# A change to a kernel

A Trainium2 kernel in raw Bass. Each change is traced through the code before it is run; then its result is given, and at the end why.

## The kernel

This version passes the check below. Parts that the changes do not touch are left out, as marked.

~~~python
from contextlib import ExitStack
import concourse.bass as bass
from concourse import mybir
F32 = mybir.dt.float32
F32R = mybir.dt.float32r
I32 = mybir.dt.int32
ALU = mybir.AluOpType
ACT = mybir.ActivationFunctionType
AX_X = mybir.AxisListType.X
P = 128
BANK = 512
EPS = 1e-5
DMA_INC = 16
HALF_LOWEST = -3.0e38
PAD_FROM = 96
STRIP = 32
# ... lines 17 to 20 left out
        self.model = self.model_t * P
        self.ctx_t = ctx_t.shape[1]
        self.toks = ctx_t.shape[2]
        self.batches, self.keys = mask.shape
        self.heads = w_proj.shape[0]
        self.dim = w_proj.shape[2] * P
        self.dim_t = self.dim // P
        self.row = self.heads * self.keys
        self.half = self.row // 2
# ... lines 30 to 35 left out
        self.rest = self.keys - self.main
        self.rest_toks = self.batches * self.rest
        self.rest_rows = self.heads * self.rest
        self.key_t = -(-self.row // P)
        self.per_batch = self.tiles // self.batches
# ... lines 41 to 44 left out
def build(nc, x_tiles, x_rows, ctx_t, wk, wq_t, wv, wo, mask, gamma, beta, out):
    s = Shapes(x_tiles, ctx_t, wk, wo, mask)
    T, H, USES = s.tiles, s.heads, 2 * s.heads
    W_RING, XT_RING, X_RING, OUT_RING = 3, 2, 3, 3
# ... lines 49 to 51 left out
    FREE_VW = 3
    FULL_PROJ, FULL_OUT = 3, 2
    RESTS_OF_VECTOR = (USES - 1,)
    STRIPS = P // STRIP
    NPAIRS = T // 2
    A11, A12, A22, S1, S2, S3, S4 = range(7)
    T1, T2, T4, T3 = range(4)
    PRODUCTS, SPLITS, COMBINED = 7, 4, 5
    KT = s.model_t // 2
    T_ORDER = (T1, T3, T2, T4)
    T_STEPS = {T1: 3, T3: 5, T2: 6, T4: 8}
    T_PARTS = [(n, b) for b in range(s.batches) for n in T_ORDER]
    t_no = {part: n + 1 for n, part in enumerate(T_PARTS)}
    assert CHUNK == 2 and s.per_batch % 2 == 0
    with ExitStack() as stack:
        def sb(name, shape, dt=F32):
            return stack.enter_context(nc.sbuf_tensor(name, shape, dt))
        def sem(name):
            return stack.enter_context(nc.semaphore(name))
# ... lines 71 to 85 left out
        with ExitStack() as late:
            def lt(name, shape, dt=F32):
                return late.enter_context(nc.sbuf_tensor(name, shape, dt))
# ... lines 89 to 98 left out
        with ExitStack() as raw:
            w_proj_sb = [raw.enter_context(nc.sbuf_tensor(f"w_proj{n}", [P, s.dim_t, s.ctx_t, P], F32))
                         for n in range(W_RING)]
            w_out_sb = [raw.enter_context(nc.sbuf_tensor(f"w_out{n}", [P, s.model_t, s.dim_t, P], F32))
# ... lines 103 to 108 left out
        rest = [sb(f"rest{n}", [P, 2, s.toks]) for n in range(2)]
# ... lines 110 to 114 left out
        w_proj_hi, wo_lo_odd, t_sb = [], [], []
        def vw_and_proj(name, n):
            with ExitStack() as early:
                early.enter_context(nc.sbuf_tensor(f"vw_first{n}", [P, FREE_VW, s.batches, s.model], F32R))
                w_proj_hi.append(early.enter_context(nc.sbuf_tensor(f"w_proj_hi{n}", [P, s.dim_t, s.ctx_t, P], F32R)))
            with ExitStack() as early:
                early.enter_context(nc.sbuf_tensor(f"vw_taken{n}", [P, FREE_VW, s.batches, s.model], F32R))
                if n == 0:
                    t_sb.extend(early.enter_context(nc.sbuf_tensor(f"t_sb{b}", [P, KT, s.kept_half], F32))
                                for b in range(s.batches + 1))
                else:
                    wo_lo_odd.append(early.enter_context(nc.sbuf_tensor("wo_lo_odd", [P, s.model_t, s.dim_t, P], F32R)))
            return sb(name, [P, s.key_t, s.batches, s.model], F32R)
        vw_hi = vw_and_proj("vw_hi", 0)
        vw_lo = vw_and_proj("vw_lo", 1)
        with ExitStack() as spare:
            first_keys = spare.enter_context(nc.sbuf_tensor("first_keys", [P, s.dim_t, s.toks], F32))
        xt_in = [sb(f"xt_in{n}", [P, CHUNK, s.model]) for n in range(XT_RING)]
        t_hi0 = sb("t_hi0", [P, 3, KT, s.kept_half], F32R)
        sb("gap11", [P, 3 * KT * (s.half - s.kept_half)])
        t_lo0 = sb("t_lo0", [P, 3, KT, s.kept_half], F32R)
        sb("gap12", [P, 3 * KT * (s.half - s.kept_half)])
# ... lines 137 to 145 stand in the diff
        neg_max = [sb(f"neg_max{n}", [P, H]) for n in range(2)]
        sums = [sb(f"sums{n}", [P, H]) for n in range(2)]
        inv_sums = sb("inv_sums", [P, H])
        stats = sb("stats", [P, 1, 6])
# ... lines 150 to 152 left out
        with ExitStack() as early:
            def et(name, shape, dt=F32):
                return early.enter_context(nc.sbuf_tensor(name, shape, dt))
            w_out_hi = [et("w_out_hi0", [P, s.model_t, s.dim_t, P], F32R), w_out_hi1]
            with ExitStack() as parts:
                second_keys = parts.enter_context(nc.sbuf_tensor("second_keys", [P, s.kept_row], F32))
            wo_lo_late = et("wo_lo_late", [P, s.model_t, s.dim_t, P], F32R)
            v_rest = [et(f"v_rest{n}", [P, s.dim_t, STRIP]) for n in range(2)]
            ctx_turned = et("ctx_turned", [P, s.ctx_t, s.toks])
            rest_rows = et("rest_rows", [P, s.batches, s.model])
# ... lines 163 to 180 left out
        pairs = [stack.enter_context(nc.psum_tensor(f"pair{n}", [P, 2, 512], F32)) for n in range(4)]
# ... lines 182 to 190 left out
        HALF_HEADS = s.heads // 2
        slots_a = bank_a[:, 0:HALF_HEADS * s.slot].rearrange("p (h k) -> p h k", k=s.slot)
        scores_a, kept_a = slots_a[:, :, 0:s.keys], slots_a[:, :, 0:s.kept]
        ps_vw, ps_strips = pairs[2][:, 0, 0:s.model], pairs[2][:, 1, 0:P]
        sum_z, sum_w = pairs[1][:, :, 0:s.kept_half], pairs[3][:, :, 0:s.kept_half]
# ... lines 196 to 203 left out
        ld_rest = [sem(f"ld_rest{n}") for n in range(2)]
# ... lines 205 to 209 left out
        act_ctx_hi, act_p_hi, act_o_hi = sem("act_ctx_hi"), sem("act_p_hi"), sem("act_o_hi")
        act_kv_hi, act_a_hi, act_strip, act_vw_hi = sem("act_kv_hi"), sem("act_a_hi"), sem("act_strip"), sem("act_vw_hi")
# ... lines 212 to 215 left out
        dve_mask, dve_ctx_lo, dve_o_lo = sem("dve_mask"), sem("dve_ctx_lo"), sem("dve_o_lo")
        dve_kv_lo, dve_rest = sem("dve_kv_lo"), sem("dve_rest")
        dve_a_lo, dve_vw_lo = sem("dve_a_lo"), sem("dve_vw_lo")
        dve_max, dve_inv, dve_prob = sem("dve_max"), sem("dve_inv"), sem("dve_prob")
        dve_pt_lo, dve_resid, dve_stats, dve_mv = sem("dve_pt_lo"), sem("dve_resid"), sem("dve_stats"), sem("dve_mv")
        dve_ve, dve_rows, dve_t, dve_t_lo = sem("dve_ve"), sem("dve_rows"), sem("dve_t"), sem("dve_t_lo")
        dve_comb, dve_half_max = sem("dve_comb"), sem("dve_half_max")
        dve_rel, dve_first_keys, dve_last_key = sem("dve_rel"), sem("dve_first_keys"), sem("dve_last_key")
        dve_centred, dve_pad, dve_last = sem("dve_centred"), sem("dve_pad"), sem("dve_last")
        pool_const, pool_p_lo = sem("pool_const"), sem("pool_p_lo")
        pool_rstd, pool_out = sem("pool_rstd"), sem("pool_out")
        pool_sum, pool_xo_lo = sem("pool_sum"), sem("pool_xo_lo")
        pool_o_lo, pool_v_rest, pool_turned = sem("pool_o_lo"), sem("pool_v_rest"), sem("pool_turned")
# ... lines 229 to 237 left out
        def first(pair, u):
# ... lines 239 to 265 left out
        def half_cols(w, half):
            return w[:, 2 * half:2 * half + 2, :, :]
# ... lines 268 to 280 left out
        def split_before(u):
            return sum(not whole_out(v) for v in range(u))
        def rests_before(u, of_vector):
            return 2 * sum(not whole_out(v) and by_vector(v) == of_vector for v in range(u))
        def by_vector(u):
            return u < H or u in RESTS_OF_VECTOR
        def values(u, k, low):
            at = low * s.toks + s.rest
# ... lines 289 to 296 left out
        def place(h, b):
            return h ^ b
        def values_lo(u):
            return wo_lo_even if (u - H) % 2 == 0 else wo_lo_odd[0] if u < H + 5 else wo_lo_late
# ... lines 301 to 313 left out
            return nth_product(p, 4 if p < 2 else 5)
        def use_w_out(u):
            return use(u - (W_RING if u % W_RING == 0 else 0), W_RING)
# ... lines 317 to 323 stand in the diff
                    (y, hi[1][1], lo[1][1], ALU.add), (w, y, z, ALU.subtract),
# ... lines 325 to 331 stand in the diff
            return range(T_STEPS[T_ORDER[at - 1]] if at else 0, T_STEPS[n])
        def t_done(n, b):
            ahead = [part for part in T_PARTS if t_no[part] <= t_no[n, b]]
            return sum(len(steps_of(m)) for m, _ in ahead)
        def batch_of(p):
            return 2 * p // s.per_batch
        kv_scale = [float(s.dim) ** -0.5] * H + [1.0] * H
        block = stack.enter_context(nc.Block())
        @block.sync
        def _(sp):
            xt_v = x_tiles.rearrange("t p k q -> p t (k q)")
            x_v = x_rows.rearrange("(t p) n -> p t n", p=P)
            def load_xt(c):
                if c < XT_RING:
                    sp.wait_ge(dve_first_keys, 2)
                else:
                    sp.wait_ge(act_xo_hi, SPLITS * (c - XT_RING + 1))
                    sp.wait_ge(pool_sum, 4 * (c - XT_RING + 1))
                    sp.wait_ge(pool_xo_lo, SPLITS * (c - XT_RING + 1))
                sp.dma_start(xt_in[c % XT_RING][:, :, :], xt_v[:, CHUNK * c:CHUNK * (c + 1), :])\
                  .then_inc(ld_xt[c % XT_RING], DMA_INC)
            def load_x(c):
                if c >= X_RING:
                    sp.wait_ge(dve_resid, CHUNK * (c - X_RING + 1))
                sp.dma_start(x_in[c % X_RING][:, :, :], x_v[:, CHUNK * c:CHUNK * (c + 1), :])\
                  .then_inc(ld_x[c % X_RING], DMA_INC)
            def load_w_proj(u):
                src = (wk, wv)[u // H][u % H]
                if u >= W_RING:
                    sp.wait_ge(pe_proj, 2 * (u - W_RING + 1))
                if u == 0:
                    for m in range(1, s.dim_t, 2):
                        sp.dma_start(tile_cols(w_proj_sb[0], m), tile_cols(src, m)).then_inc(ld_first[m], DMA_INC)
                elif u == 1:
                    for m in range(1, s.dim_t, 2):
                        sp.dma_start(tile_cols(w_proj_sb[1], m), tile_cols(src, m)).then_inc(ld_second[m], DMA_INC)
                else:
                    sp.dma_start(w_proj_sb[u % W_RING][:, :, :, :], src).then_inc(ld_w_proj[u % W_RING], DMA_INC)
            def load_w_out(u):
                src = (wq_t, wo)[u // H][u % H]
                if u >= W_RING:
                    sp.wait_ge(pe_outp, 2 * (u - W_RING + 1))
                if u == 0:
                    for half in range(2):
                        sp.dma_start(half_cols(w_out_sb[0], half), half_cols(src, half)).then_inc(ld_third[half], DMA_INC)
                else:
# ... lines 378 to 389 stand in the diff
                if u + 1 < USES:
                    load_w_proj(u + 1)
                if u == 1:
                    sp.wait_ge(pe_proj, 1)
                load_w_out(u)
                if u >= H + W_RING:
                    move_strips(u - H - W_RING)
                if u == H:
                    sp.dma_start(gamma_sb[:, :], gamma.partition_broadcast(P)).then_inc(ld_gamma, DMA_INC)
                    sp.dma_start(beta_sb[:, :], beta.partition_broadcast(P)).then_inc(ld_beta, DMA_INC)
                if H + 2 <= u < H + 2 + XT_RING:
                    load_xt(u - H - 2)
            for h in range(H - W_RING, H):
                move_strips(h)
            sp.wait_ge(pe_outp, 2 * USES)
            for c in range(X_RING):
                load_x(c)
            for i in range(T + OUT_RING):
# ... lines 408 to 412 left out
                if t == LAST:
                    sp.wait_ge(dve_last, 2)
                    sp.dma_start(out[t * P:(t + 1) * P, 0:COLS], out_sb[t % OUT_RING][:, 0:COLS])\
                      .then_inc(stored[t % OUT_RING], DMA_INC)
                elif t >= 0:
                    sp.wait_ge(pool_out, t + 1)
                    if t == LAST - 1:
                        sp.wait_ge(dve_last, 1)
                    sp.dma_start(out[t * P:(t + 1) * P, :], out_sb[t % OUT_RING][:, :])\
                      .then_inc(stored[t % OUT_RING], DMA_INC)
            for n in range(OUT_RING):
                sp.wait_ge(stored[n], DMA_INC * len(range(n, T, OUT_RING)))
            sp.wait_ge(stored_last, DMA_INC)
        @block.tensor
        def _(pe):
# ... lines 428 to 472 left out
            def out_product_full(u):
# ... lines 474 to 477 left out
                for m in range(s.model_t):
                    half = m // 2
                    if u == 0 and m % 2 == 0:
                        pe.wait_ge(ld_third[half], DMA_INC)
                    elif m == 0:
                        pe.wait_ge(ld_w_out[u % W_RING], use_w_out(u))
                    if u > 0 and m % 2 == 0:
                        pe.wait_ge(dve_a_lo, 2 * (u - 1) + half + 1)
# ... lines 486 to 488 left out
            def out_product(u):
                wait_kv(u, 1)
                for m in range(s.model_t):
                    half = m // 2
                    if m % 2 == 0:
                        pe.wait_ge(act_o_hi, 2 * split_before(u) + half + 1)
                        pe.wait_ge(dve_o_lo, rests_before(u, True) + half + 1)
                        pe.wait_ge(dve_a_lo, 2 * (u - 1) + half + 1)
                    mm = short_product(ps_outp[half], m % 2, w_out_hi[u % 2], w_out_lo[u % W_RING],
                                       kv_split(u), m, s.dim_t)
                    if m % 2:
                        mm.then_inc(pe_outp, 1)
            def value_product(u):
                h = u - H
                hi, lo = wide(w_out_hi[u % 2]), wide(values_lo(u))
                wait_kv(u, 1)
                if h == 0:
                    pe.wait_ge(dve_a_lo, 2 * H)
                else:
                    pe.wait_ge(dve_vw_lo, 2 * h)
# ... lines 509 to 516 stand in the diff
                                       stop=(k == s.dim_t - 1 and n == len(passes) - 1))
                mm.then_inc(pe_outp, 1)
            def value_strips(u):
                h, w = u - H, wide(w_out_sb[u % W_RING])
                pe.wait_ge(pool_v_rest, h + 1)
                pe.wait_ge(ld_w_out[u % W_RING], use_w_out(u))
                if h == 0:
                    pe.wait_ge(dve_a_lo, 2 * H)
                else:
                    pe.wait_ge(act_strip, h)
                for k in range(s.dim_t):
                    for g in range(STRIPS):
                        mm = pe.matmul(ps_strips[g * STRIP:(g + 1) * STRIP, :], v_rest[u % 2][:, k, :],
                                       w[:, k, g * P:(g + 1) * P], start=(k == 0), stop=(k == s.dim_t - 1))
# ... lines 531 to 541 left out
            def open_bank_a():
                taken = HALF_HEADS * s.slot
                pe.wait_ge(act_t_hi, len(T_PARTS))
                pe.wait_ge(dve_t_lo, len(T_PARTS))
# ... lines 546 to 569 left out
            def last_products(p):
# ... lines 571 to 575 left out
                product(p, kept_heads(bank_b[:, 0:s.kept_half]), A22, t_at(t_hi, a_hi, T4, b), t_at(t_lo, a_lo, T4, b), False)
            def transpose_prob(i):
# ... lines 578 to 580 left out
                else:
                    pe.wait_ge(dve_vw_lo, 2 * H)
                    pe.wait_ge(act_strip, H)
                for j in range(s.key_t - 1):
                    pe.transpose(ps_pt[:, j // 4, (j % 4) * P:(j % 4 + 1) * P], mains_of(prob[i % 2][:, :])[:, j, :],
                                 identity[:, :])
                j = s.key_t - 1
                mm = pe.transpose(ps_pt[0:s.rest_rows, j // 4, (j % 4) * P:(j % 4 + 1) * P],
                                  prob_rest[i % 2][:, :], identity[:, :])
# ... lines 590 to 595 stand in the diff
                hi, lo = pt_hi[i % 2], pt_lo[i % 2]
                passes = [(hi, vw_hi), (hi, vw_lo), (lo, vw_hi)]
                for j in range(s.key_t):
                    for n, (ps, v) in enumerate(passes):
                        mm = pe.matmul(ps_out[:, i % 2, 0:s.model], ps[:, j, :], v[:, j, b, :],
                                       start=(j == 0 and n == 0),
                                       stop=(j == s.key_t - 1 and n == len(passes) - 1))
                mm.then_inc(pe_out, 1)
            def last_out_rows():
                b = LAST // s.per_batch
# ... lines 606 to 608 left out
                passes = [(hi, vw_hi), (hi, vw_lo), (lo, vw_hi)]
# ... lines 610 to 618 left out
            pe.wait_ge(ld_ctx, DMA_INC)
            project_full(0)
            for u in range(USES):
# ... lines 622 to 631 left out
                elif u < USES - 1:
# ... lines 633 to 641 left out
            product_s3(0)
            last_products(0)
            first_products(1)
            product_on_a(1)
# ... lines 646 to 652 stand in the diff
                a = 2 * p
                first_products(p)
                transpose_prob(a - 2)
                out_rows(a - 3)
# ... lines 657 to 667 left out
        def _(act):
            for w, ld, to in ((wk[0], ld_first, w_proj_sb[0]), (wk[1], ld_second, w_proj_sb[1])):
                for m in range(0, s.dim_t, 2):
                    act.dma_start(tile_cols(to, m), tile_cols(w, m)).then_inc(ld[m], DMA_INC)
            act.dma_start(mask_sb[:, :], mask.rearrange("b k -> (b k)").partition_broadcast(P)).then_inc(ld_mask, DMA_INC)
            def round_rel():
                act.wait_ge(dve_rel, 1)
                act.activation(rel_split[:, :, 0:s.kept_toks], ctx_rel[:, :, :], ACT.Copy).then_inc(act_ctx_hi, 1)
            def round_w_proj(u):
                act.wait_ge(ld_w_proj[u % W_RING], use_w_proj(u))
                if u >= FULL_PROJ + 2:
                    act.wait_ge(pe_proj, 2 * (u - 1))
                for half in range(2):
                    act.activation(half_cols(w_proj_hi[u % 2], half), half_cols(w_proj_sb[u % W_RING], half),
                                   ACT.Copy).then_inc(act_p_hi, 1)
            def round_w_out(u):
                act.wait_ge(ld_w_out[u % W_RING], use_w_out(u))
                if u > FULL_OUT:
                    act.wait_ge(pe_outp, 2 * (u - 1))
                for half in range(2):
                    act.activation(half_cols(w_out_hi[u % 2], half), half_cols(w_out_sb[u % W_RING], half),
                                   ACT.Copy).then_inc(act_o_hi, 1)
            def round_kv(u):
                if u >= 2:
                    act.wait_ge(pe_outp, 2 * (u - 1))
                to = first_keys if u == 0 else kv_full[u] if whole_out(u) else kv_split(u)
                toks = s.toks if u == 0 else toks_of(u)
                for half in range(2):
                    act.wait_ge(pe_proj, 2 * u + half + 1)
                    act.activation(to[:, 2 * half:2 * half + 2, 0:toks], whole_proj(u, half),
                                   ACT.Copy, scale=kv_scale[u]).then_inc(act_kv_hi, 1)
            def take_out_product(u, half):
                act.wait_ge(pe_outp, 2 * u + half + 1)
                act.activation(head_cols(a_hi, half, u), by_batch(first(ps_outp[half], u)), ACT.Copy).then_inc(act_a_hi, 1)
            def split_vw(h):
                act.wait_ge(pe_outp, main_done(h))
# ... lines 704 to 725 stand in the diff
                    act.wait_ge(dve_rows, s.batches)
                else:
                    act.wait_ge(act_exp_a, p)
                act.activation(scores_a, mask_bias[:, batch_of(p), :].rearrange("p (h k) -> p h k", k=s.keys),
                               ACT.Copy).then_inc(act_seed, 1)
            def exps_first(p):
                i = 2 * p
                act.wait_ge(dve_half_max, p + 1)
                for h in range(H):
# ... lines 735 to 739 left out
                    at = h % HALF_HEADS * s.keys
# ... lines 741 to 752 left out
            def round_t(n, b):
                act.wait_ge(dve_t, t_done(n, b))
                act.activation(t_at(t_hi, a_hi, n, b), t_sum(n, b), ACT.Copy).then_inc(act_t_hi, 1)
            def round_blocks(p):
                c = p
                act.wait_ge(ld_xt[c % XT_RING], use(c, XT_RING))
                if p >= 2:
                    act.wait_ge(pe_prod, PRODUCTS * (p - 1))
                elif p == 1:
                    act.wait_ge(pe_outp, 2 * (USES - 2))
                else:
                    act.wait_ge(pe_proj, 2 * (USES - 1))
                act.activation(xo_hi[p % 2][:, A11:A12 + 1, :, :],
                               xt_in[c % XT_RING][:, 0, :].rearrange("p (b k q) -> p b k q", b=2, q=P),
                               ACT.Copy).then_inc(act_xo_hi, 1)
                act.activation(xo_hi[p % 2][:, A22, :, :], block_of(c, 1, 1), ACT.Copy).then_inc(act_xo_hi, 1)
            def round_sums(p):
                act.wait_ge(pool_sum, 4 * p + 2)
                act.activation(xo_hi[p % 2][:, S1:S2 + 1, :, :], x_sum[:, 0:2, :, :], ACT.Copy).then_inc(act_xo_hi, 1)
                act.wait_ge(pool_sum, 4 * p + 4)
                act.activation(xo_hi[p % 2][:, S3:S4 + 1, :, :], x_sum[:, 2:4, :, :], ACT.Copy).then_inc(act_xo_hi, 1)
            def copy_s1(p):
# ... lines 775 to 777 left out
                act.activation(kept_heads(s1[:, :]), kept_a, ACT.Copy).then_inc(act_s1, 1)
            def split_pt(i):
# ... lines 780 to 782 left out
                act.activation(pt_hi[i % 2][:, :, :], pt_blocks, ACT.Copy).then_inc(act_pt_hi, 1)
            def scale(i):
# ... lines 785 to 787 left out
                act.activation(c, c, ACT.Copy, scale=rstd[i % 2][:, 0:1]).then_inc(act_scaled, 1)
            def scale_first_half(i):
# ... lines 790 to 792 left out
                act.activation(c, c, ACT.Copy, scale=rstd[i % 2][:, 0:1]).then_inc(act_scaled, 1)
            def last_x():
# ... lines 795 to 798 left out
                act.activation(last_ab, halves_of(x_in[c % X_RING][:, LAST % CHUNK, :]), ACT.Copy).then_inc(act_x, 1)
            round_rel()
            round_kv(0)
            for u in range(USES):
                if u + 1 < USES and u >= H:
                    round_w_out(u + 1)
                if u + 1 < USES:
# ... lines 806 to 836 stand in the diff
            exps_second(0)
            split_pt(0)
            round_blocks(2)
# ... lines 840 to 845 stand in the diff
                copy_s1(p)
                split_pt(a - 2)
                if p > 2:
                    scale(a - 4)
                if p + 1 < NPAIRS:
                    round_blocks(p + 1)
                    round_sums(p + 1)
# ... lines 853 to 865 left out
            act.dma_start(out[LAST * P:T * P, COLS:s.model], out_sb[LAST % OUT_RING][:, COLS:s.model])\
               .then_inc(stored_last, DMA_INC)
        @block.vector
        def _(dve):
            def relate_ctx():
                dve.wait_ge(ld_ctx, DMA_INC)
# ... lines 872 to 877 left out
            def split_rel():
                dve.wait_ge(act_ctx_hi, 1)
                dve.tensor_tensor(rel_split[:, :, s.kept_toks:2 * s.kept_toks], ctx_rel[:, :, :],
                                  rel_split[:, :, 0:s.kept_toks].bitcast(F32), ALU.subtract).then_inc(dve_ctx_lo, 1)
# ... lines 882 to 889 left out
            def bias_of_mask():
                dve.wait_ge(ld_mask, DMA_INC)
                dve.tensor_scalar(mask_low[:, :], mask_sb[:, :], 0.0, HALF_LOWEST, ALU.is_equal, ALU.mult)\
                   .then_inc(dve_mask, 1)
            def split_w_out(u):
                to = w_out_lo[u % W_RING] if u < H else values_lo(u)
                for half in range(2):
                    dve.wait_ge(act_o_hi, 2 * split_before(u) + half + 1)
                    dve.tensor_tensor(half_cols(to, half), half_cols(w_out_sb[u % W_RING], half),
                                      half_cols(w_out_hi[u % 2], half).bitcast(F32), ALU.subtract)\
                       .then_inc(dve_o_lo, 1)
# ... lines 901 to 904 left out
            def split_kv(u):
                for half in range(2):
# ... lines 907 to 909 left out
                    if whole(u):
                        dve.scalar_tensor_tensor(out=tiles[:, :, toks:2 * toks], in0=whole_proj(u, half),
                                                 scalar=kv_scale[u], in1=tiles[:, :, 0:toks].bitcast(F32),
                                                 op0=ALU.mult, op1=ALU.subtract).then_inc(dve_kv_lo, 1)
                        continue
                    r = next_rest()[:, :, 0:toks]
                    dve.scalar_tensor_tensor(out=r, in0=first(ps_proj[half], u), scalar=kv_scale[u],
                                             in1=tiles[:, :, 0:toks].bitcast(F32), op0=ALU.mult,
                                             op1=ALU.subtract).then_inc(dve_rest, 1)
# ... lines 919 to 922 left out
            def take_out_product(u, half):
                pair = ps_outp[half]
                if u < FULL_OUT:
                    dve.wait_ge(act_a_hi, 2 * u + half + 1)
                    dve.tensor_tensor(head_cols(a_lo, half, u), by_batch(first(pair, u)),
                                      head_cols(a_hi, half, u).bitcast(F32), ALU.subtract).then_inc(dve_a_lo, 1)
                else:
                    r = by_batch(next_rest()[:, :, 0:s.kept_toks])
                    dve.wait_ge(act_a_hi, 2 * u + half + 1)
                    dve.tensor_tensor(r, by_batch(first(pair, u)), head_cols(a_hi, half, u).bitcast(F32), ALU.subtract)\
                       .then_inc(dve_rest, 1)
                    dve.wait_ge(dve_rest, rests[0])
                    dve.tensor_tensor(head_cols(a_lo, half, u), by_batch(second(pair, u)), r, ALU.add)\
                       .then_inc(dve_a_lo, 1)
            def split_vw(h):
                for n in range(2):
                    dve.wait_ge(act_vw_hi, 2 * h + n + 1)
                    dve.tensor_tensor(vw_half(vw_lo, h, n), ps_vw[n * s.main:(n + 1) * s.main, :],
                                      vw_half(vw_hi, h, n).bitcast(F32), ALU.subtract).then_inc(dve_vw_lo, 1)
            def split_rest(b):
                dve.wait_ge(act_vw_hi, 2 * H + b + 1)
                dve.tensor_tensor(vw_lo[0:s.rest_rows, s.key_t - 1, b, :], rest_rows[0:s.rest_rows, b, :],
                                  vw_hi[0:s.rest_rows, s.key_t - 1, b, :].bitcast(F32), ALU.subtract)\
# ... lines 946 to 951 stand in the diff
                for b in range(s.batches):
# ... lines 953 to 972 stand in the diff
                                  t_at(t_hi, a_hi, n, b).bitcast(F32), ALU.subtract).then_inc(dve_t_lo, 1)
            def combine_first(p):
                add_u2(p)
# ... lines 976 to 988 left out
            def last_key_bias(p, heads):
                at = batch_of(p) * s.keys + s.kept
# ... lines 991 to 1001 left out
            def max_of(to, src):
                return dve.tensor_reduce(to, src, AX_X, ALU.max, negate=True)
# ... lines 1004 to 1008 left out
                if p > 0:
                    dve.wait_ge(act_exp, a - 1)
                max_of(neg_max[a % 2][:, 0:HALF_HEADS], scores_a).then_inc(dve_half_max, 1)
# ... lines 1012 to 1017 stand in the diff
                dve.tensor_tensor(kept_of(c12[:, :]), kept_heads(bank_d[:, 0:s.kept_half]), kept_heads(w2), ALU.add)\
                   .then_inc(dve_comb, 1)
                dve.wait_ge(dve_comb, COMBINED * p + 4)
# ... lines 1021 to 1045 left out
            def split_pt(i):
                dve.wait_ge(act_pt_hi, i + 1)
                dve.tensor_tensor(pt_lo[i % 2][:, :, :], pt_blocks, pt_hi[i % 2][:, :, :].bitcast(F32),
                                  ALU.subtract).then_inc(dve_pt_lo, 1)
            def residual(i):
# ... lines 1051 to 1054 left out
                if i == 0:
                    dve.wait_ge(ld_gamma, DMA_INC)
# ... lines 1057 to 1059 left out
            def layer_norm(i):
                moments(i)
                centre(i, ps_out[:, i % 2, 0:s.model])
            def moments(i):
                y = ps_out[:, i % 2, 0:s.model]
# ... lines 1065 to 1070 left out
            def add_eps(i):
                mv = mean_var[i % 2]
                dve.wait_ge(dve_mv, i + 1)
                if i >= 2:
                    dve.wait_ge(pool_rstd, i - 1)
# ... lines 1076 to 1081 stand in the diff
                                         op0=ALU.subtract, op1=ALU.mult).then_inc(dve_centred, 1)
            def finish(i, cols):
                last = i % OUT_RING
                dve.wait_ge(pool_rstd, i + 1)
                dve.wait_ge(dve_centred, i + 1)
                dve.wait_ge(stored[last], DMA_INC * (i // OUT_RING))
                dve.scalar_tensor_tensor(out=out_sb[last][:, cols], in0=centred[i % 2][:, cols],
# ... lines 1089 to 1093 left out
            def last_centre():
# ... lines 1095 to 1099 left out
                dve.scalar_tensor_tensor(out=halves_of(centred[LAST % 2][:, :]), in0=last_ab, scalar=mv[:, 0:1],
                                         in1=halves_of(gamma_sb[:, :]), op0=ALU.subtract, op1=ALU.mult)\
                   .then_inc(dve_centred, 1)
            relate_ctx()
            split_rel()
# ... lines 1105 to 1110 stand in the diff
                    take_out_product(u, 0)
                    if not whole_out(u + 1) and by_vector(u + 1):
# ... lines 1113 to 1151 stand in the diff
            combine_c22(1)
            split_pt(0)
            normalise(1)
            combine_c12(1)
# ... lines 1156 to 1159 left out
            moments(0)
            for p in range(2, NPAIRS):
                a = 2 * p
                if p == 2:
# ... lines 1164 to 1169 stand in the diff
                    normalise(a - 1)
                    split_pt(a - 2)
                residual(a - 3)
                moments(a - 3)
                combine_c22(p)
                max_c11(p)
                centre(a - 3, ps_out[:, (a - 3) % 2, 0:s.model])
# ... lines 1177 to 1179 left out
                normalise(a)
                residual(a - 2)
                moments(a - 2)
                if p == NPAIRS - 1:
                    normalise(a + 1)
                    split_pt(a)
                centre(a - 2, ps_out[:, (a - 2) % 2, 0:s.model])
            residual(T - 3)
            layer_norm(T - 3)
            split_pt(T - 1)
            residual(T - 2)
            layer_norm(T - 2)
            last_moments(0)
            finish(LAST - 1, slice(COLS, s.model))
# ... lines 1194 to 1196 left out
            finish(LAST, slice(COLS, s.model))
        @block.gpsimd
        def _(pool):
# ... lines 1200 to 1210 left out
            def shift(i):
                pool.wait_ge(act_scaled, i + 1)
                if i >= OUT_RING:
                    pool.wait_ge(stored[i % OUT_RING], DMA_INC * (i // OUT_RING))
                pool.tensor_tensor(out_sb[i % OUT_RING][:, :], centred[i % 2][:, :], beta_sb[:, :], ALU.add)\
                    .then_inc(pool_out, 1)
            def shift_first_half(i):
                pool.wait_ge(act_scaled, i + 1)
                pool.wait_ge(stored[i % OUT_RING], DMA_INC * (i // OUT_RING))
                pool.tensor_tensor(out_sb[i % OUT_RING][:, 0:COLS], centred[i % 2][:, 0:COLS], beta_sb[:, 0:COLS],
                                   ALU.add).then_inc(pool_out, 1)
            def block_sums(p):
# ... lines 1223 to 1227 left out
                if p == 0:
                    pool.wait_ge(pe_proj, 2 * (USES - 2))
# ... lines 1230 to 1234 left out
                pool.tensor_tensor(sum2, sum1, a11, ALU.subtract).then_inc(pool_sum, 1)
                pool.tensor_tensor(sum3, a11, a21, ALU.subtract).then_inc(pool_sum, 1)
                pool.wait_ge(pool_sum, 4 * p + 2)
                pool.tensor_tensor(sum4, a12, sum2, ALU.subtract).then_inc(pool_sum, 1)
            def split_block(p, block, count, rounded):
# ... lines 1240 to 1242 left out
                elif p == 1:
                    pool.wait_ge(pe_outp, 2 * USES)
                else:
                    pool.wait_ge(pe_proj, 2 * USES)
# ... lines 1247 to 1250 left out
                pool.tensor_tensor(xo_lo[p % 2][:, blocks, :, :], src, xo_hi[p % 2][:, blocks, :, :].bitcast(F32),
                                   ALU.subtract).then_inc(pool_xo_lo, 1)
            def split_sums(p, block, rounded):
                pool.wait_ge(act_xo_hi, SPLITS * p + rounded)
                blocks, at = slice(block, block + 2), block - S1
                pool.tensor_tensor(xo_lo[p % 2][:, blocks, :, :], x_sum[:, at:at + 2, :, :],
                                   xo_hi[p % 2][:, blocks, :, :].bitcast(F32), ALU.subtract).then_inc(pool_xo_lo, 1)
            for v in v_rest:
                pool.memset(v[:, :, s.rest_toks:STRIP], 0.0)
            pool.wait_ge(ld_ctx, DMA_INC)
            for b in range(s.batches):
                pool.tensor_copy(ctx_turned[:, :, (1 - b) * s.keys:(2 - b) * s.keys],
                                 ctx_sb[:, :, b * s.keys:(b + 1) * s.keys]).then_inc(pool_turned, 1)
            for u in (v for v in range(USES) if not whole(v)):
                for half in range(2):
                    pool.wait_ge(act_p_hi, 2 * rounded_before(u) + half + 1)
                    pool.tensor_tensor(half_cols(w_proj_lo[u % W_RING], half), half_cols(w_proj_sb[u % W_RING], half),
                                       half_cols(w_proj_hi[u % 2], half).bitcast(F32), ALU.subtract)\
# ... lines 1269 to 1278 stand in the diff
                    pool.wait_ge(pe_outp, 2 * (u - 1))
                pool.tensor_tensor(v_rest[u % 2][:, :, 0:s.rest_toks].rearrange("p m (n k) -> p m n k", n=2),
                                   rest_values(u, 0), rest_values(u, 1), ALU.add)\
                    .then_inc(pool_v_rest, 1)
                if u == USES - 2:
# ... lines 1284 to 1288 left out
            pool.wait_ge(ld_beta, DMA_INC)
# ... lines 1290 to 1313 left out
def kernel(x, ctx_768, mask_BxS2_if1, L0_xattn_Wq, L0_xattn_Wk, L0_xattn_Wv, L0_xattn_Wo, L0_xattn_gamma,
# ... lines 1315 to 1318 left out
    batches, queries, model = x.shape
# ... lines 1320 to 1352 left out
~~~

## The check

Each version is built for the chip and then run in the instruction-level simulator with its race detector on. The run must end, and the outputs must be finite and agree with the reference within bounds. A version can fail by a data race, a semaphore race, a deadlock, NaN or inf, wrong values, a read of memory that it has not written, or a refusal by the build. The simulator fills memory that was never written with NaN and refuses most reads of bytes that still belong to an earlier tile. The race detector takes semaphore waits and drains, with what follows from them, as order. Queue order serves between TensorE's matmuls and transposes, except in the row-tile case below; on another engine it does not order a compute instruction's write after an earlier compute instruction's read, whatever the distance. It also counts as data races, when nothing orders them, two engines on one PSUM bank and 32-partition quadrant, reads included; two matmuls from different row tiles of one tiling mode into one bank and quadrant; and two Pool instructions in which different Q7 cores both read or both write the same 16 partitions, the cores being counted from each operand's start partition. A wait on an engine's compute instruction covers its earlier compute instructions. Most reads of SBUF or PSUM bytes last written under another tensor's name are refused, padding included.

## Change 1, to the kernel above

~~~diff
--- before.py
+++ after.py
@@ -137,9 +137,9 @@
         t_hi1 = sb("t_hi1", [P, 3, KT, s.kept_half], F32R)
         sb("gap13", [P, 3 * KT * (s.half - s.kept_half)])
         t_hi, t_lo = [t_hi0, t_hi1], [t_lo0, t_lo1]
+        with ExitStack() as early:
+            strip_sb = [early.enter_context(nc.sbuf_tensor(f"strip_sb{n}", [P, s.model], F32)) for n in range(2)]
         c12 = sb("c12", [P, s.half])
-        with ExitStack() as early:
-            strip_sb = [early.enter_context(nc.sbuf_tensor(f"strip_sb{n}", [P, P], F32)) for n in range(2)]
         prob_rest = [sb(f"prob_rest{n}", [P, s.rest_rows]) for n in range(2)]
         sb("gap2", [P, 288 - 2 * s.rest_rows])
         prob1 = sb("prob1", [P, s.row])
@@ -317,7 +317,7 @@
         def use_w_proj(u):
             return use(u - (W_RING if u % W_RING < 2 else 0), W_RING)
         def right_steps(b):
-            x, y, z, w = t_sb[b][:, :, :], t_sb[s.batches][:, :, :], sum_z, sum_w
+            x, y, z, w = t_sb[2 * b][:, :, :], t_sb[1][:, :, :], sum_z, sum_w
             hi = [[right(a_hi, b, half, cols).bitcast(F32) for cols in range(2)] for half in range(2)]
             lo = [[right(a_lo, b, half, cols).bitcast(F32) for cols in range(2)] for half in range(2)]
             return [(z, hi[0][1], lo[0][1], ALU.add), (w, z, hi[0][0], ALU.subtract), (x, w, lo[0][0], ALU.subtract),
@@ -325,7 +325,7 @@
                     (z, y, x, ALU.subtract),
                     (w, hi[1][0], z, ALU.subtract), (x, w, lo[1][0], ALU.add)]
         def t_sum(n, b):
-            return {T1: t_sb[b][:, :, :], T3: sum_w, T2: sum_z, T4: t_sb[b][:, :, :]}[n]
+            return {T1: t_sb[2 * b][:, :, :], T3: sum_w, T2: sum_z, T4: t_sb[2 * b][:, :, :]}[n]
         t_steps = [right_steps(b) for b in range(s.batches)]
         def steps_of(n):
             at = T_ORDER.index(n)
@@ -378,12 +378,11 @@
                     sp.dma_start(w_out_sb[u % W_RING][:, :, :, :], src).then_inc(ld_w_out[u % W_RING], DMA_INC)
             def move_strips(h):
                 sp.wait_ge(act_strip, h + 1)
-                for g in range(STRIPS):
-                    for n in range(s.batches):
-                        b = (h + n) % 2
-                        to, at = place(h, b) * s.rest, g * STRIP + n * s.rest
-                        sp.dma_start(rest_rows[to:to + s.rest, b, g * P:(g + 1) * P],
-                                     strip_sb[h % 2][at:at + s.rest, :]).then_inc(ld_rest[h % 2], DMA_INC)
+                for n in range(s.batches):
+                    b = (h + n) % 2
+                    to = place(h, b) * s.rest
+                    sp.dma_start(rest_rows[to:to + s.rest, b, :], strip_sb[h % 2][n * s.rest:(n + 1) * s.rest, :])\
+                      .then_inc(ld_rest[h % 2], DMA_INC)
             sp.dma_start(ctx_sb[:, :, :], ctx_t).then_inc(ld_ctx, DMA_INC)
             load_w_proj(0)
             for u in range(USES):
@@ -509,8 +508,10 @@
                 for k in range(s.dim_t):
                     if k % 2 == 0:
                         pe.wait_ge(act_o_hi, 2 * split_before(u) + k // 2 + 1)
-                        pe.wait_ge(dve_o_lo if by_vector(u) else pool_o_lo,
-                                   rests_before(u, by_vector(u)) + k // 2 + 1)
+                    if not by_vector(u):
+                        pe.wait_ge(pool_o_lo, 2 * rests_before(u, False) + k + 1)
+                    elif k % 2 == 0:
+                        pe.wait_ge(dve_o_lo, rests_before(u, True) + k // 2 + 1)
                     passes = [(0, hi), (0, lo), (1, hi)]
                     for n, (low, w) in enumerate(passes):
                         mm = pe.matmul(ps_vw, values(u, k, low), w[:, k, :], start=(k == 0 and n == 0),
@@ -590,6 +591,8 @@
                 mm.then_inc(pe_pt, 1)
             def out_rows(i):
                 b = i // s.per_batch
+                if i % s.per_batch == 0:
+                    pe.wait_ge(dve_vw_lo, 2 * H + b + 1)
                 pe.wait_ge(dve_pt_lo, i + 1)
                 if i >= 2:
                     pe.wait_ge(dve_centred, i - 1)
@@ -646,7 +649,6 @@
             transpose_prob(0)
             product_s3(1)
             last_products(1)
-            pe.wait_ge(dve_vw_lo, 2 * H + s.batches)
             out_rows(0)
             transpose_prob(1)
             for p in range(2, NPAIRS):
@@ -704,22 +706,26 @@
                 if h == 0:
                     act.wait_ge(pe_proj, 2 * H)
                 elif h // 2 == FREE_VW:
-                    act.wait_ge(dve_t_lo, len(T_PARTS))
+                    act.wait_ge(dve_t_lo, t_no[T4, 0])
+                    act.wait_ge(dve_t, t_done(T2, 1))
                 for n in range(2):
                     act.activation(vw_half(vw_hi, h, n), ps_vw[n * s.main:(n + 1) * s.main, :], ACT.Copy)\
                        .then_inc(act_vw_hi, 1)
             def take_strips(h):
                 act.wait_ge(pe_outp, strips_done(h))
                 if h >= 2:
-                    act.wait_ge(ld_rest[h % 2], DMA_INC * STRIPS * s.batches * (h // 2))
-                act.activation(strip_sb[h % 2][:, :], ps_strips, ACT.Copy).then_inc(act_strip, 1)
-            def split_rest():
-                for n in range(2):
-                    act.wait_ge(ld_rest[n], DMA_INC * STRIPS * s.batches * (H // 2))
-                act.wait_ge(dve_pad, 2)
-                for b in range(s.batches):
-                    act.activation(vw_hi[0:s.rest_rows, s.key_t - 1, b, :], rest_rows[0:s.rest_rows, b, :], ACT.Copy)\
-                       .then_inc(act_vw_hi, 1)
+                    act.wait_ge(ld_rest[h % 2], DMA_INC * s.batches * (h // 2))
+                for g in range(STRIPS):
+                    e = act.activation(strip_sb[h % 2][0:s.rest_toks, g * P:(g + 1) * P],
+                                       ps_strips[g * STRIP:g * STRIP + s.rest_toks, :], ACT.Copy)
+                e.then_inc(act_strip, 1)
+            def split_rest(b):
+                if b == 0:
+                    for n in range(2):
+                        act.wait_ge(ld_rest[n], DMA_INC * s.batches * (H // 2))
+                    act.wait_ge(dve_pad, 2)
+                act.activation(vw_hi[0:s.rest_rows, s.key_t - 1, b, :], rest_rows[0:s.rest_rows, b, :], ACT.Copy)\
+                   .then_inc(act_vw_hi, 1)
             def seed(p):
                 if p == 0:
                     act.wait_ge(pe_open, 1)
@@ -806,31 +812,41 @@
                     round_kv(u + 1)
                 if u + 2 < USES and not whole(u + 2):
                     round_w_proj(u + 2)
-                if H < u <= H + 4:
-                    b = (u - H - 1) // 2
-                    if (u - H) % 2:
-                        round_t(T3, b)
-                        round_t(T2, b)
-                if u == USES - 2:
-                    round_blocks(0)
-                    round_sums(0)
                 if u < H:
                     take_out_product(u, 0)
                     if not whole_out(u + 1):
                         round_w_out(u + 1)
                     take_out_product(u, 1)
-                elif u < USES - 1:
-                    split_vw(u - H)
-                    take_strips(u - H)
-                    if u < H + 4:
-                        round_t(T4 if (u - H) % 2 else T1, (u - H) // 2)
-                else:
+                    continue
+                if u == H + 1:
+                    round_t(T3, 0)
+                elif u == H + 4:
+                    round_t(T3, 1)
+                elif u == USES - 3:
+                    round_blocks(0)
+                elif u == USES - 2:
+                    round_sums(0)
+                elif u == USES - 1:
                     seed(0)
                     take_strips(u - H)
                     round_blocks(1)
-                    split_vw(u - H)
+                split_vw(u - H)
+                if u < USES - 1:
+                    take_strips(u - H)
+                if u == H:
+                    round_t(T1, 0)
+                elif u == H + 1:
+                    round_t(T2, 0)
+                elif u == H + 2:
+                    round_t(T4, 0)
+                elif u == H + 3:
+                    round_t(T1, 1)
+                elif u == H + 4:
+                    round_t(T2, 1)
+                elif u == H + 5:
+                    round_t(T4, 1)
             copy_s1(0)
-            split_rest()
+            split_rest(0)
             round_sums(1)
             exps_first(0)
             copy_s1(1)
@@ -840,6 +856,7 @@
             round_sums(2)
             exps_first(1)
             split_pt(1)
+            split_rest(1)
             exps_second(1)
             for p in range(2, NPAIRS):
                 a = 2 * p
@@ -946,6 +963,8 @@
                    .then_inc(dve_vw_lo, 1)
             def clear_pad(v):
                 dve.wait_ge(pe_proj, 2 * H)
+                if v is vw_hi:
+                    dve.wait_ge(dve_t_lo, len(T_PARTS))
                 dve.memset(v[PAD_FROM:P, s.key_t - 1, :, :].bitcast(F32), 0.0).then_inc(dve_pad, 1)
             def bias_rows():
                 dve.wait_ge(dve_mask, 1)
@@ -953,20 +972,18 @@
                     low = mask_low[:, b * s.keys:(b + 1) * s.keys].unsqueeze(1).to_broadcast([P, H // 2, s.keys])
                     dve.tensor_tensor(mask_bias[:, b, :].rearrange("p (h k) -> p h k", h=H // 2), low, low, ALU.add)\
                        .then_inc(dve_rows, 1)
-            def right_sum(n, b):
-                if n == T1:
-                    dve.wait_ge(dve_a_lo, 2 * H)
-                if n == T1 and b > 0:
-                    dve.wait_ge(dve_t_lo, t_no[T2, b - 1])
-                elif n == T4:
-                    dve.wait_ge(dve_t_lo, t_no[T2, b])
-                done = t_done(n, b) - len(steps_of(n))
-                for k in steps_of(n):
+            def right_sum(b, first, last):
+                for k in range(first, last):
+                    if k == 0:
+                        dve.wait_ge(dve_a_lo, 2 * H)
+                    if k == 0 and b > 0:
+                        dve.wait_ge(dve_t_lo, t_no[T2, b - 1])
+                    elif k == T_STEPS[T2]:
+                        dve.wait_ge(dve_t_lo, t_no[T2, b])
+                    if b or k:
+                        dve.wait_ge(dve_t, b * T_STEPS[T4] + k)
                     to, x, y, op = t_steps[b][k]
-                    if done:
-                        dve.wait_ge(dve_t, done)
                     dve.tensor_tensor(to, x, y, op).then_inc(dve_t, 1)
-                    done += 1
             def split_t(n, b):
                 dve.wait_ge(act_t_hi, t_no[n, b])
                 dve.tensor_tensor(t_at(t_lo, a_lo, n, b), t_sum(n, b),
@@ -1012,6 +1029,8 @@
             def combine_c12(p):
                 a = 2 * p
                 dve.wait_ge(pe_prod, PRODUCTS * p + 6)
+                if p == 0:
+                    dve.wait_ge(ld_rest[0], DMA_INC * s.batches * (H // 2))
                 if new_batch(p):
                     low = last_key_bias(p, HALF_HEADS)
                     dve.tensor_tensor(last_of(c12[:, :]), low, low, ALU.add).then_inc(dve_last_key, 1)
@@ -1076,6 +1095,8 @@
                 dve.tensor_scalar(var_eps[i % 2][:, :], mv[:, 1:2], EPS, None, ALU.add).then_inc(dve_ve, 1)
             def centre(i, y):
                 mv = mean_var[i % 2]
+                if i == 0:
+                    dve.wait_ge(dve_vw_lo, 2 * H + s.batches)
                 if i >= 2:
                     dve.wait_ge(pool_out, i - 1)
                 dve.scalar_tensor_tensor(out=centred[i % 2][:, :], in0=y, scalar=mv[:, 0:1], in1=gamma_sb[:, :],
@@ -1105,6 +1126,8 @@
             relate_first_keys()
             bias_of_mask()
             for u in range(USES):
+                if H <= u < USES - 1 and by_vector(u + 1):
+                    split_w_out(u + 1)
                 if u + 1 < USES and not whole_out(u + 1):
                     split_kv(u + 1)
                 if u < H:
@@ -1113,39 +1136,46 @@
                         split_w_out(u + 1)
                     take_out_product(u, 1)
                     continue
-                if u == H + 4:
+                if u == H:
+                    right_sum(0, 0, 3)
+                elif u == H + 1:
+                    right_sum(0, 5, 6)
+                    split_t(T1, 0)
+                    split_t(T3, 0)
+                elif u == H + 2:
+                    split_t(T2, 0)
+                    right_sum(0, 6, 8)
+                elif u == H + 3:
+                    split_t(T4, 0)
+                    right_sum(1, 2, 4)
+                elif u == H + 4:
+                    right_sum(1, 5, 6)
+                    split_t(T1, 1)
+                elif u == H + 5:
+                    split_t(T2, 1)
+                    right_sum(1, 6, 8)
+                elif u == H + 6:
                     split_t(T4, 1)
-                elif u < H + 4:
-                    b = (u - H) // 2
-                    if (u - H) % 2:
-                        split_t(T1, b)
-                        split_t(T3, b)
-                        split_t(T2, b)
-                    else:
-                        if b:
-                            split_t(T4, b - 1)
-                        right_sum(T1, b)
-                if u + 1 < USES and by_vector(u + 1):
-                    split_w_out(u + 1)
                 split_vw(u - H)
-                if u < H + 4:
-                    if (u - H) % 2:
-                        right_sum(T4, b)
-                    else:
-                        right_sum(T3, b)
-                        right_sum(T2, b)
+                if u == H:
+                    right_sum(0, 3, 5)
+                elif u == H + 2:
+                    right_sum(1, 0, 2)
+                elif u == H + 3:
+                    right_sum(1, 4, 5)
                 elif u == H + 4:
+                    split_t(T3, 1)
+                elif u == H + 5:
+                    clear_pad(vw_lo)
                     bias_rows()
-                elif u == H + 5:
+                elif u == H + 6:
                     clear_pad(vw_hi)
-                    clear_pad(vw_lo)
             combine_first(0)
             max_c11(0)
             combine_c22(0)
             combine_c12(0)
             combine_c21(0)
-            for b in range(s.batches):
-                split_rest(b)
+            split_rest(0)
             normalise(0)
             combine_first(1)
             max_c11(1)
@@ -1164,6 +1194,7 @@
                     normalise(a - 1)
                     combine_first(p)
                     split_pt(a - 2)
+                    split_rest(1)
                     centre(0, ps_out[:, 0, 0:s.model])
                 else:
                     combine_first(p)
@@ -1269,10 +1300,11 @@
                         .then_inc(pool_p_lo, 1)
             for u in range(H, USES):
                 if not by_vector(u):
-                    for half in range(2):
-                        pool.wait_ge(act_o_hi, 2 * split_before(u) + half + 1)
-                        pool.tensor_tensor(half_cols(values_lo(u), half), half_cols(w_out_sb[u % W_RING], half),
-                                           half_cols(w_out_hi[u % 2], half).bitcast(F32), ALU.subtract)\
+                    for k in range(s.dim_t):
+                        if k % 2 == 0:
+                            pool.wait_ge(act_o_hi, 2 * split_before(u) + k // 2 + 1)
+                        pool.tensor_tensor(values_lo(u)[:, k, :, :], w_out_sb[u % W_RING][:, k, :, :],
+                                           w_out_hi[u % 2][:, k, :, :].bitcast(F32), ALU.subtract)\
                             .then_inc(pool_o_lo, 1)
                 pool.wait_ge(dve_kv_lo, 2 * split_before(u) + 2)
                 if u >= H + 2:
~~~

### Trace

1. Hunks in order.
- `strip_sb` goes from `[P, P]` to `[P, s.model]` and sits before `c12`, so it aliases `c12`, `prob_rest`, `gap2` and part of `prob1`.
- `right_steps`, `t_sum`: x is `t_sb[2*b]`, y is `t_sb[1]`.
- `move_strips`: `batches` DMAs per head; `ld_rest` counts change.
- `value_product`, pool: `pool_o_lo` counts per k.
- `out_rows`: per-batch wait on `dve_vw_lo`; the single old wait is removed.
- ACT: `split_vw` waits, four-part `take_strips`, `split_rest(b)`, new places for `round_t` and `round_blocks(0)`.
- DVE: `clear_pad`, `right_sum(b, first, last)`, waits in `combine_c12` and `centre`, earlier `split_w_out`, later `split_rest(1)`.

2. Numbers. `USES-3`, `FREE_VW = 3`, `PAD_FROM = 96` and the halves fit H = 8, USES = 16, two batches, keys 77, main 64, rest 13, model 512, dim_t 4. These are inferred, since the input shapes are left out.

3. Strip aliasing. In floats: strip 0 is 0..512, strip 1 is 512..1024; c12 is 0..308, `prob_rest` plus `gap2` is 312..600, prob1 is 600..1216. Can `c12` be written while a DMA reads strip 0? `combine_c12(0)` now waits `ld_rest[0]` at `DMA_INC * s.batches * (H // 2)` = 128, which is all of heads 0, 2, 4, 6. Strip 1 does not reach c12. `normalise(0)` follows DVE `split_rest(0)`, which waits `act_vw_hi` 17, and ACT waits both `ld_rest` at 128 before that. The `exps_*` calls come after `split_rest(0)` on ACT. Closed for the named writers.

4. Strip copies. Source `ps_strips[g*32 : g*32+26, :]`, destination partitions 0..25; starts are quadrant-aligned and 26 rows fit. The destination is SBUF fp32. Only the last copy increments, and a wait covers earlier instructions, so `pe.wait_ge(act_strip, h)` covers all four reads. The DMA reads rows 0..12 and 13..25, all 512 columns written. Per head 32 is added; `take_strips(2)` waits 32 and `take_strips(6)` waits 96. The full count is used, as the Trainium skill's DMA page requires.

5. T sequence. Steps 0..7 give T1 after 3, T3 after 5, T2 after 6, T4 after 8. ACT order is T1,T3 | T2 | T4 | T1,T3,T2,T4 over u = 8, 9, 9, 10, 11, 12, 12, 13, which matches `t_no` 1..8. DVE splits run T1,T3 (9), T2 (10), T4 (11), T1,T3 (12), T2 (13), T4 (14): the same order.

6. T deadlock. ACT u=9 T3 needs `dve_t` 5, given by DVE after `split_vw(0)`, which needs only ACT u=8. ACT u=10 T4 needs 8, given before DVE `split_vw(2)`. ACT u=11 needs 11, given before `split_vw(3)`. ACT u=12 T3 needs 13, given after `split_vw(3)`. ACT u=13 T4 needs 16, given before `split_vw(5)`. No cycle.

7. Overwrites. Step 6 writes w and step 7 writes x after `dve_t_lo` 3 (b=0) or 7 (b=1), so the T1, T3 and T2 reads are over. Batch 1 step 0 writes z after `dve_t_lo` 3 and `dve_t` 8, which covers step 6's read of z. Step 2 of batch 1 writes `t_sb[2]` while T4 of batch 0 is still in `t_sb[0]`. Step 3 of batch 1 writes y after `dve_t` 11, beyond the old step 5. Closed.

8. PSUM banks. The Trainium skill's PSUM page makes even two reads of one bank and quadrant collide. While ACT reads `sum_w` for T3, DVE step 5 writes `sum_z` from SBUF: pairs 3 and 1. While ACT reads `sum_z` for T2 of batch 1, DVE may read `sum_w` in `split_t(T3, 1)`: again distinct. Step 6 touches both pairs only after the T2 split. No collision.

9. `t_sb` under vw_hi. At 608 floats each, tile j=3 covers `t_sb[0]` and the start of `t_sb[1]`; j=4 covers the rest and `t_sb[2]`. `split_vw(6)` waits `dve_t_lo` 4 (last reader of `t_sb[0]`) and `dve_t` 14 (step 5 of batch 1, last reader of y). `clear_pad(vw_hi)` waits `dve_t_lo` 8, and ACT `split_rest(0)` waits `dve_pad` 2, so j=4 is free too. `clear_pad(vw_lo)` at u=13 follows `split_vw(5)`, hence product 13, past the last use of `wo_lo_odd` by unit 11.

10. `split_w_out(15)` ahead of `split_kv(15)`: is `wo_lo_late` still being read by unit 13? `act_o_hi` comes from `round_w_out(15)`, which waits `pe_outp` 28, so unit 13 is done. The move is ordered.

11. Pool by k: four increments per unit; PE waits `2 * rests_before(u, False) + k + 1`, with rests_before two per unit, so 4 per earlier unit. The `act_o_hi` wait at even k covers two k. Slices start at partition 0.

12. `round_blocks(0)` at ACT u=13 waits `pe_proj` 30; `round_kv(14)` just before already waited 30, so no hang. Formerly `round_kv(15)` implied 32 as well. The explicit 30 names unit 14; which raw buffer `xo_hi[0]` covers is left out. `ld_xt[0]` is issued by SP at u=10. `round_sums(0)` stays at u=14.

13. `split_rest(1)` later. PE `out_rows(0)` waits `dve_vw_lo` 17, and batch 1's first row waits 18; the b index keeps the reads apart, and both pads are cleared earlier. ACT performs it before `exps_second(1)`, DVE at p == 2, long before a batch-1 row is needed, so no cycle. `rest_rows` lives longer and shares space with tensors in left-out lines; `centre(0)` has `dve.wait_ge(dve_vw_lo, 2 * H + s.batches)`, which protects `centred` if that is the overlap. Whether another early-written tensor overlaps is not shown.

14. Weighing. No printed access is unordered and no wait lacks its increment. The riskiest new access is the `c12` write over `strip_sb[0]`, closed by the `ld_rest[0]` wait of 128. The remaining exposure is a race through unseen placement of `rest_rows` or `xo_hi[0]`. The forecast is a pass.

Verdict before the run: it passes the check (chance of passing: 71 in 100).

### Result

The version passed the check. It also gave the right result on a Trainium2 chip.

## Why change 1 passed

A near version failed with a data race:

~~~text
RaceCondition: Single-core race (core 0)
READ(rest_rows) without proper synchronization with prior op WRITE(centred0) which is DVE instruction #191, but this READ is only synchronized with DVE instructions through #189.
[cut]
~~~

From that version to this one:

~~~diff
--- before.py
+++ after.py
@@ -1096,4 +1096,6 @@
             def centre(i, y):
                 mv = mean_var[i % 2]
+                if i == 0:
+                    dve.wait_ge(dve_vw_lo, 2 * H + s.batches)
                 if i >= 2:
                     dve.wait_ge(pool_out, i - 1)
@@ -1193,4 +1195,5 @@
                     combine_first(p)
                     split_pt(a - 2)
+                    split_rest(1)
                     centre(0, ps_out[:, 0, 0:s.model])
                 else:
@@ -1213,6 +1216,4 @@
                     split_pt(a)
                 centre(a - 2, ps_out[:, (a - 2) % 2, 0:s.model])
-                if p == 2:
-                    split_rest(1)
             residual(T - 3)
             layer_norm(T - 3)
~~~

The easiest place to break is the late `split_rest(1)`. It keeps `rest_rows` needed until DVE reaches p == 2, where `centre(0, ...)` writes the first centred tile. The allocation of `centred` is left out, but the near version's message pairs `READ(rest_rows)` with `WRITE(centred0)`, so the two tiles share bytes.

In that version DVE ran `split_rest(1)` only at the end of the p == 2 trip, after both `centre(0, ...)` and `centre(a - 2, ...)`, which is i = 2 there. Both write `centred[0]`, and `centre` had no wait for i == 0. The message puts the write at DVE #191 and has the read ordered only through #189. It names neither the reading instruction nor which of the two `centre` calls #191 is. Both the ACT and the DVE half of `split_rest(1)` read those rows, and the DVE half came after both writes.

Here DVE's `split_rest(1)` comes first, and `dve.wait_ge(dve_vw_lo, 2 * H + s.batches)` precedes the write. That count is reached only by the DVE subtract of batch 1, which itself waits `act_vw_hi` at `2 * H + b + 1`, so both the ACT and the DVE read are over. The move alone would not order the write after the DVE read: by the check's text, queue order outside TensorE does not order a write after an earlier read, while a semaphore wait does.

Another reuse, `c12` over `strip_sb[0]`, is held by the `ld_rest[0]` wait in `combine_c12(0)`.

The trace in hindsight. Step 13 decided it: it found the `centre(0)` wait and tied it to `centred` over `rest_rows`, though only as "if that is the overlap", because that allocation is left out. The near version's message settles that overlap. Step 14 ranked the `c12` write over the strips as riskiest; its `ld_rest[0]` count recounts to 16 × 2 × 4 = 128, and the near version's failure was in the other reuse. The pass settles for the check the doubts about the unseen placement of `rest_rows` and `xo_hi[0]`; the chip run gave the right result. Step 2's shapes were inferred, and step 12 left the bytes under `xo_hi[0]` open.

To carry over. When a change delays the last read of a tile whose bytes are reused, find the first writer of the reusing tile and check that it comes behind a wait or an explicit drain that shows that last read complete, even when reader and writer share the Vector engine.
